# A change to a kernel

A Trainium2 kernel in raw Bass. Each change is traced through the code before it is run; then its result is given, and at the end why.

## The inputs

The reference program's inputs, by name, type and shape:

~~~text
x: float32 [6250, 128]
src: int32 [106250]
dst: int32 [106250]
edge_attr_20: float32 [106250, 20]
edge_weight: float32 [106250]
L0_gnn_phi_w1: float32 [3, 256, 256]
L0_gnn_phi_b1: float32 [3, 256]
L0_gnn_phi_w2: float32 [3, 256, 128]
L0_gnn_phi_b2: float32 [3, 128]
L0_gnn_psi_w1: float32 [3, 128, 256]
L0_gnn_psi_b1: float32 [3, 256]
L0_gnn_psi_w2: float32 [3, 256, 128]
L0_gnn_psi_b2: float32 [3, 128]
L0_gnn_proj_w: float32 [128, 128]
L0_gnn_proj_b: float32 [128]
L1_gnn_W_in2f: float32 [128, 128]
L1_gnn_W_f1: float32 [20, 128]
L1_gnn_b_f1: float32 [128]
L1_gnn_W_f2: float32 [128, 128]
L1_gnn_b_f2: float32 [128]
L1_gnn_W_o1: float32 [128, 128]
L1_gnn_b_o1: float32 [128]
L1_gnn_W_o2: float32 [128, 128]
L1_gnn_b_o2: float32 [128]
~~~

## The kernel

This version passes the check below. Parts that the changes do not touch are left out, as marked.

~~~python
import numpy as np
import concourse.bass as bass
from concourse import mybir
from contextlib import ExitStack
F32 = mybir.dt.float32
BF16 = mybir.dt.bfloat16
I32 = mybir.dt.int32
ALU = mybir.AluOpType
ACT = mybir.ActivationFunctionType
P = 128
NODES, EDGES, D, H, RBF, LAYERS = 6250, 106250, 128, 256, 20, 3
TILES = 4
GROUP = TILES * P
UNROLL = 4
GROUPS = -(-EDGES // (GROUP * UNROLL)) * UNROLL
AHEAD = 4
TABLE = (GROUPS + AHEAD) * TILES
WIN = 42
WIN3 = 3 * WIN
CHUNK = 512
CHUNKS = -(-NODES // CHUNK)
NPAD = CHUNK * CHUNKS
CT = CHUNK // P
NB = -(-NODES // P)
# ... lines 25 to 28 left out
SPARE = SORTED + NB
# ... lines 30 to 35 stand in the diff
    ctx = ExitStack()
    with ctx:
        def sb(name, shape, dt=F32):
            return ctx.enter_context(nc.sbuf_tensor(name, shape, dt))
        def ps(name, shape, dt=F32):
            return ctx.enter_context(nc.psum_tensor(name, shape, dt))
        def sem(name):
            return ctx.enter_context(nc.semaphore(name))
# ... lines 44 to 49 stand in the diff
        v1 = sb("v1", [P, LAYERS, H])
        v2 = sb("v2", [P, LAYERS, 2, D])
        b1_bc = sb("b1_bc", [P, LAYERS, H])
        b2_col = sb("b2_col", [P, LAYERS])
        c1_col = sb("c1_col", [P, LAYERS, 2])
        c2_col = sb("c2_col", [P, LAYERS])
        c2_bc = sb("c2_bc", [P, D])
        pw = sb("pw", [P, D])
        pb_col = sb("pb_col", [P, 1])
# ... lines 59 to 69 left out
        ones = sb("ones", [P, P])
# ... lines 71 to 74 left out
        iota1 = sb("iota1", [P, WIN])
# ... lines 76 to 81 stand in the diff
        idx = sb("idx", [P, UNROLL * TILES], I32)
        G = sb("G", [P, UNROLL, TILES * H])
        A3 = sb("A3", [WIN3, UNROLL, H], BF16)
        hot3 = sb("hot3", [P, 2, TILES, WIN3], BF16)
        hotT = sb("hotT", [WIN3, 2, GROUP], BF16)
        hot = sb("hot", [P, UNROLL, TILES, WIN])
        M = sb("M", [P, 2, TILES * H])
        agg = sb("agg", [P, 3, NPAD])
        inv = sb("inv", [P, NPAD])
        hT = sb("hT", [P, NPAD])
# ... lines 92 to 99 left out
        m_b = G[:, 0, 0:CHUNK]
        t_b = G[:, 0, CHUNK:2 * CHUNK]
        u_b = G[:, 1, :].rearrange("p (h n) -> p h n", h=2)
        r_b = G[:, 2, 0:CHUNK]
        xres = G[:, 2, CHUNK:2 * CHUNK]
        h_b = G[:, 3, 0:CHUNK]
        x_b = G[:, 3, CHUNK:2 * CHUNK]
        xres_t = xres.rearrange("p (t d) -> p t d", d=D)
        Bst = M[:, :, 0:2 * H].rearrange("p s (t f) -> p s t f", t=2)
        Af = M[:, 0, 2 * H:4 * H].rearrange("p (t f) -> p t f", t=2)
        Ar = M[:, 1, 2 * H:4 * H].rearrange("p (t f) -> p t f", t=2)
        A3st = sb("A3st", [P, 2, 2, 3, H], BF16)
# ... lines 112 to 117 stand in the diff
            at = taken[0]
            taken[0] += n
            assert taken[0] <= 2 * NPAD
            words = zone[:, at:at + n]
            return words if dt == F32 else words.bitcast(dt)
# ... lines 123 to 128 left out
        groups_i = part(NB, I32)
        zero_list_f = part(NB + TAIL)
        col_end = part(1)
        taken[0] = 0
        fbuf = part(UNROLL * GROUP)[0:RBF, :].rearrange("p (s e) -> p s e", s=UNROLL)
# ... lines 134 to 139 stand in the diff
        iota_t = part(SORTED)
        zero_rows = part(ROW)
        zero_list = part(NB + TAIL, I32)
        node_base = part(SORTED, I32)
# ... lines 144 to 146 left out
        PX = ps("PX", [P, 4, 512])
        PO = ps("PO", [P, 2, 512])
        PT = ps("PT", [P, 2, 512])
        PTb = [PT[:, s, :].bitcast(BF16) for s in range(2)]
        tab_bank = [PO, PT]
        s_w = sem("weights_in")
        s_tab = sem("edge_tables_in")
        s_pool0 = sem("pool_constants")
# ... lines 155 to 160 stand in the diff
        s_hot = sem("hot_built")
# ... lines 162 to 167 left out
        s_acc = sem("agg_added")
        s_zero = sem("agg_zeroed")
        s_z = sem("z_ready")
        s_t = sem("vector_step")
        s_m = sem("mean_ready")
# ... lines 173 to 178 stand in the diff
        s_at = sem("A_split_step")
# ... lines 180 to 182 left out
        s_xres = sem("x_rows_in")
        s_y = sem("y_ready")
# ... lines 185 to 189 left out
        s_keep = sem("features_kept")
# ... lines 191 to 221 left out
        s_xj = sem("rows_by_edge_copied")
# ... lines 223 to 232 left out
        s_norm = sem("rows_normed")
# ... lines 234 to 239 stand in the diff
            sp.dma_start(src_t[:, :], src).then_inc(s_tab, 16)
            sp.dma_start(G[:, 0, 0:TABLE].bitcast(I32), dst).then_inc(s_tab, 16)
            sp.dma_start(hT[:, :], xT).then_inc(s_tab, 16)
            loads = [
                (w1[:, :, 0:H], phi_w1[:, 0:P, :].rearrange("l p f -> p l f")),
# ... lines 245 to 276 left out
            def stored(eng, n):
                for half in range(2):
                    eng.wait_ge(s_store[half], (n + 1) * CHUNKS * 32)
            def load_window(l, g, u):
# ... lines 281 to 285 left out
                sp.dma_start(A3[:, u, 0:width], table[bass.ds(b * 3, WIN3), :]).then_inc(s_win[u], 16)
            with nc.allow_non_contiguous_dma(reason="rows of a table"):
# ... lines 288 to 290 left out
                for l in range(LAYERS):
                    stored(sp, l)
                    for u in range(UNROLL):
                        load_window(l, u, u)
# ... lines 295 to 308 stand in the diff
                                     "(t p c) f -> p t (c f)", p=P, c=3),
                                 H3st.rearrange("p t c f -> p t (c f)")).then_inc(s_xres, 16)
                sp.dma_start(rcut_t, rcut).then_inc(s_rcut, 16)
                sp.wait_ge(s_list, 1)
                with sp.Fori(0, NB + TAIL, 1) as n:
                    at = sp.value_load(zero_list[0:1, bass.ds(n, 1)], min_val=0, max_val=SPARE + NB - 1)
                    sp.dma_start(sorted_d[bass.ds(at * GROUP, GROUP), :].rearrange("(t p) w -> p t w", p=P),
                                 zero_rows.unsqueeze(1).to_broadcast([P, TILES, ROW])).then_inc(s_clear, 16)
                def load_f(i, u):
                    g = i * UNROLL + u
                    if not (isinstance(g, int) and g < UNROLL):
                        sp.wait_ge(s_Z, g - UNROLL + 1)
# ... lines 321 to 326 stand in the diff
                with sp.Fori(1, GROUPS // UNROLL, 1) as i:
# ... lines 328 to 353 left out
        def _(pool):
# ... lines 355 to 385 left out
            def rows_in_out(l, i):
                for u in range(UNROLL):
# ... lines 388 to 395 left out
                    for j in range(TILES):
                        at = bass.IndirectOffsetOnAxis(ap=idx[:, u * TILES + j:u * TILES + j + 1], axis=0)
                        if l < LAYERS:
                            pool.indirect_dma_start(
                                out=G[:, u, j * H:(j + 1) * H], out_offset=None, in_=B_d[l][:, :], in_offset=at,
                                bounds_check=last_row, oob_is_err=False).then_inc(s_G[u], 16)
                        else:
                            pool.indirect_dma_start(
                                out=sorted_d[:, :], out_offset=at, in_=rows[:, u, j, :], in_offset=None,
                                bounds_check=last_row, oob_is_err=False).then_inc(s_G[u], 16)
            with pool.Fori(0, CHUNKS, 1) as k:
                third_part(0, k)
            for l in range(LAYERS):
                for half in range(2):
                    pool.wait_ge(s_store[half], (l + 1) * CHUNKS * 32)
# ... lines 411 to 423 stand in the diff
                pool.wait_ge(s_z, (LAYERS - 1) * CHUNKS + k + 1)
                pool.tensor_copy(agg[:, 0, chunk(k)], zeros[:, 0:1].to_broadcast([P, CHUNK])).then_inc(s_zero, 1)
            pool.iota(iota_t, pattern=[[1, SORTED]], base=0, channel_multiplier=0,
                      allow_small_or_imprecise_dtypes=True).then_inc(s_zero, 1)
            pool.memset(zero_rows, 0.0).then_inc(s_zero, 1)
            with pool.Fori(0, CHUNKS, 1) as k:
                pool.wait_ge(s_hs, 3 * k + 3)
# ... lines 431 to 436 stand in the diff
                rows_in_out(LAYERS, i)
        @block.scalar
        def _(act):
# ... lines 440 to 442 left out
            def copy_B(n, k):
                for half in range(2):
                    q = (n * CHUNKS + k) * 2 + half
                    act.wait_ge(s_at, 3 * q + 1)
                    if not (isinstance(q, int) and q < 2):
                        act.wait_ge(s_store[half], (n * CHUNKS + k) * 32)
                    act.activation(Bst[:, half, :, :], tab_bank[half][:, :, H:2 * H], ACT.Copy).then_inc(s_bev, 1)
            def hotT_copy(c, s):
# ... lines 451 to 453 left out
                act.activation(hotT[:, s, :], PTb[s][0:WIN3, 0:GROUP], ACT.Copy).then_inc(s_hotT, 1)
            def edge_step(l, g, u):
                c = l * GROUPS + g
# ... lines 457 to 465 stand in the diff
                    edge_step(l, u, u)
# ... lines 467 to 479 stand in the diff
            with act.Fori(0, CHUNKS, 1) as k:
                act.wait_ge(s_x1p, k + 1)
                act.activation(m_b, PX[:, 0, :], ACT.Copy).then_inc(s_x1T, 1)
            def softplus_parts(c, s):
                act.wait_ge(s_Z, c + 1)
                act.activation(a_b, PX[:, s, :], ACT.Abs, bias=bf1_col[:, 0:1]).then_inc(s_abs, 1)
                act.wait_ge(s_abs, c + 1)
                act.activation(e_b, a_b, ACT.Exp, scale=-1.0).then_inc(s_exp, 1)
                act.wait_ge(s_exp, c + 1)
# ... lines 489 to 509 stand in the diff
                act.wait_ge(s_oa, 3 * k + 1)
                act.activation(t_b, m_b, ACT.Exp, scale=-1.0).then_inc(s_oa, 1)
                act.wait_ge(s_oa, 3 * k + 2)
                act.activation(xres, t_b, ACT.Ln, bias=1.0).then_inc(s_oa, 1)
# ... lines 514 to 516 left out
        def _(pe):
            pe.wait_ge(s_w, 16 * (N_W + 1))
            pe.wait_ge(s_pool0, 14)
# ... lines 520 to 527 stand in the diff
                        pe.wait_ge(s_bev, q - 1)
                        pe.wait_ge(s_am, q - 1)
                    for t in range(2):
                        mm = pe.matmul(tab_bank[half][:, t, :],
                                       h_b[:, (2 * half + t) * P:(2 * half + t + 1) * P],
                                       w1[:, n, :], start=True, stop=True)
                    mm.then_inc(s_tp, 1)
            def transposes(c, s):
# ... lines 536 to 538 left out
                for j in range(TILES):
                    mm = pe.transpose(PTb[s][0:WIN3, j * P:(j + 1) * P], hot3[:, s, j, :], ident_b[:, :])
                mm.then_inc(s_tr, 1)
            def sum_messages(l, c, s, u4):
# ... lines 543 to 545 left out
                for h in range(2):
                    for j in range(TILES):
                        mm = pe.matmul(PO[:, s, h * WIN:(h + 1) * WIN],
                                       M[:, s, j * H + h * P:j * H + (h + 1) * P], hot[:, u4, j, :],
                                       start=(j == 0), stop=(j == TILES - 1))
                if l == 0:
                    for j in range(TILES):
                        mm = pe.matmul(PO[:, s, 2 * WIN:3 * WIN], ones_b[:, :],
                                       hot[:, u4, j, :].bitcast(BF16)[:, 1::2],
                                       start=(j == 0), stop=(j == TILES - 1))
                mm.then_inc(s_seg, 1)
            def edge_step(l, i, u, first=False):
# ... lines 558 to 562 left out
                for j in range(TILES):
                    mm = pe.matmul(PX[:, 2 * (u % 2) + j // 2, (j % 2) * H:(j % 2 + 1) * H],
                                   hotT[:, u % 2, j * P:(j + 1) * P], A3[:, u, :], start=True, stop=True)
                mm.then_inc(s_X, 1)
# ... lines 567 to 573 stand in the diff
            pe.wait_ge(s_bev, 2 * CHUNKS)
            pe.wait_ge(s_am, 2 * CHUNKS)
            transposes(0, 0)
            for l in range(LAYERS):
                for u in range(UNROLL):
                    edge_step(l, 0, u, first=u == 0)
                with pe.Fori(1, GROUPS // UNROLL, 1) as i:
                    for u in range(UNROLL):
                        edge_step(l, i, u)
# ... lines 583 to 612 stand in the diff
            with pe.Fori(0, CHUNKS, 1) as k:
                pe.wait_ge(s_x1, k + 1)
                for t in range(CT):
                    mm = pe.transpose(PX[:, 0, t * P:(t + 1) * P], x_b[:, t * D:(t + 1) * D], ident[:, :])
                mm.then_inc(s_x1p, 1)
                pe.wait_ge(s_x1T, k + 1)
                for t in range(CT):
                    mm = pe.matmul(PX[:, 1, t * D:(t + 1) * D], m_b[:, t * P:(t + 1) * P], win2f[:, :],
                                   start=True, stop=True)
                mm.then_inc(s_hf, 1)
            def hidden(g, s, u4, step):
                pe.wait_ge(s_f[u4], (step + 1) * 16)
# ... lines 625 to 650 left out
            def filter_step(i, u):
                g = i * UNROLL + u
                c = LAYERS * GROUPS + g
                if u == UNROLL - 1:
                    hidden(g + 1, 0, 0, i + 1)
                else:
                    hidden(g + 1, (u + 1) % 2, u + 1, i)
                pe.wait_ge(s_hotT, c + 1)
                pe.wait_ge(s_win[u], (LAYERS * (GROUPS // UNROLL) + i + 1) * 16)
                if not (isinstance(g, int) and g < 2):
                    pe.wait_ge(s_xj, g - 1)
                    pe.wait_ge(s_prod, g - 1)
                for j in range(TILES):
                    mm = pe.matmul(PO[:, u % 2, j * D:(j + 1) * D], hotT[:, u % 2, j * P:(j + 1) * P],
                                   A3[:, u, 0:D], start=True, stop=True)
                mm.then_inc(s_X, 1)
                transposes(c + 1, (u + 1) % 2)
                pe.wait_ge(s_sp, g + 1)
                pe.matmul(PX[:, 2 + u % 2, :].rearrange("p (t d) -> p t d", d=D), ones_b[:, :],
                          bf2_3[:, :].unsqueeze(1).to_broadcast([P, TILES, D]),
                          start=True, stop=True, skip_group_check=True)
                for j in range(TILES):
                    mm = pe.matmul(PX[:, 2 + u % 2, j * D:(j + 1) * D], sp_b[:, u % 2, j * P:(j + 1) * P],
                                   wf2[:, :], start=False, stop=True, skip_group_check=True)
                mm.then_inc(s_Y, 1)
# ... lines 676 to 708 left out
        def _(dve):
# ... lines 710 to 722 left out
            dve.tensor_copy(idx[:, :], src_t[:, 0:UNROLL * TILES]).then_inc(s_idx, 2)
# ... lines 724 to 734 left out
            after_bf2(dve.scalar_tensor_tensor(out=bf2_3[:, :], in0=left, scalar=ident[:, 2:3], in1=chosen,
                                               op0=ALU.mult, op1=ALU.add))
            dve.wait_ge(s_bb, 1)
            bases = PX[:, 0, 0:GROUPS + AHEAD]
            dve.tensor_copy(base_i[:, :], bases[0:1, :]).then_inc(s_c, 1)
# ... lines 740 to 749 stand in the diff
                    q = tt * 2 + half
                    dve.wait_ge(s_tp, q + 1)
                    dve.tensor_tensor(out=Af, in0=tab_bank[half][:, :, 0:H],
                                      in1=b1_bc[:, n:n + 1, :].to_broadcast([P, 2, H]), op=ALU.add).then_inc(s_at, 1)
                    if not (isinstance(q, int) and q < 2):
                        dve.wait_ge(s_store[half], tt * 32)
                    dve.wait_ge(s_at, q * 3 + 1)
                    dve.tensor_copy(A3st[:, half, :, 0, :], Af).then_inc(s_at, 1)
                    dve.wait_ge(s_at, q * 3 + 2)
                    if not (isinstance(q, int) and q < 1):
                        dve.wait_ge(s_lo, q)
                    dve.tensor_tensor(out=Ar, in0=Af, in1=A3st[:, half, :, 0, :], op=ALU.subtract).then_inc(s_at, 1)
                    dve.wait_ge(s_at, q * 3 + 3)
                    dve.tensor_copy(A3st[:, half, :, 1, :], Ar).then_inc(s_am, 1)
            def build_hot(c, g, s, u4, sums=True):
# ... lines 765 to 768 left out
                for j in range(TILES):
# ... lines 770 to 772 left out
                    last = dve.tensor_scalar(hot3[:, s, j, :], iota3[:, :], col, None, ALU.is_equal)
# ... lines 774 to 802 left out
            def statistics(k, n):
                for t in range(CT):
                    last = dve.bn_stats(st4[:, t, :], y_b[:, t * D:(t + 1) * D])
                last.then_inc(s_bn, 1)
                dve.wait_ge(s_bn, 2 * n + 1)
                dve.tensor_copy(stats[:, bass.ds(k * CT, CT), :], st4[:, :, :])
                dve.tensor_copy(inv[:, chunk(k)], y_b).then_inc(s_bn, 1)
                dve.wait_ge(s_bn, 2 * n + 2)
            def inverse_std(n):
# ... lines 812 to 822 left out
                dve.tensor_tensor(out=veps[:, :], in0=veps[:, :], in1=std[:, :], op=ALU.add).then_inc(s_var, 1)
# ... lines 824 to 827 left out
                dve.tensor_tensor(out=rstd[:, :], in0=rstd[:, :], in1=veps[:, :], op=ALU.mult).then_inc(s_nt, 1)
                dve.wait_ge(s_nt, b + 6)
                dve.tensor_tensor(out=rstd[:, :], in0=rstd[:, :], in1=std[:, :], op=ALU.add).then_inc(s_nt, 1)
                dve.wait_ge(s_nt, b + 7)
                dve.tensor_scalar(rstd[:, :], rstd[:, :], 0.5, None, ALU.mult).then_inc(s_nt, 1)
# ... lines 833 to 835 left out
            def normalise(k, tiles):
                for t in range(tiles):
                    row = inv[:, bass.ds((k * CT + t) * D, D)]
# ... lines 839 to 849 stand in the diff
            for l in range(LAYERS):
# ... lines 851 to 855 left out
                with dve.Fori(1, GROUPS // UNROLL, 1) as i:
                    for u in range(UNROLL):
# ... lines 858 to 900 stand in the diff
                dve.wait_ge(s_nx, k + 1)
                dve.tensor_copy(x_b, inv[:, chunk(k)]).then_inc(s_x1, 1)
                hf = PX[:, 1, :].rearrange("p (t d) -> p t d", d=D)
                dve.wait_ge(s_hf, k + 1)
                dve.wait_ge(s_xres, (CHUNKS + k) * 16)
# ... lines 906 to 910 left out
            def shifted_softplus(c, s):
# ... lines 912 to 914 left out
                dve.tensor_scalar(q_b, PX[:, s, :], bf1_col[:, 0:1], 0.0, ALU.add, ALU.max).then_inc(s_q, 1)
# ... lines 916 to 1007 left out
            def filter_step(i, u):
                g = i * UNROLL + u
                c = LAYERS * GROUPS + g
                landed = (LAYERS * (GROUPS // UNROLL) + i) * TILES * 16
                if u % 2 == 0:
                    dve.wait_ge(s_G[u], landed)
                    dve.wait_ge(s_G[u + 1], landed)
                    dve.tensor_copy(idx[:, u * TILES:(u + 2) * TILES],
                                    place_i[:, bass.ds(g * TILES, 2 * TILES)]).then_inc(s_idx, 1)
                build_hot(c + 2, g + 2, u % 2, 0, sums=False)
                shifted_softplus(g + 1, (u + 1) % 2)
                dve.wait_ge(s_xj, g + 1)
                dve.wait_ge(s_Y, g + 1)
                for j in range(TILES):
                    t = bass.ds(g * TILES + j, 1)
                    dve.scalar_tensor_tensor(out=rows[:, u, j, 0:D], in0=xj_b[:, u % 2, j * D:(j + 1) * D],
                                             scalar=rcut_t[:, t], in1=PX[:, 2 + u % 2, j * D:(j + 1) * D],
                                             op0=ALU.mult, op1=ALU.mult)
# ... lines 1026 to 1031 stand in the diff
            with dve.Fori(1, GROUPS // UNROLL, 1) as i:
                for u in range(UNROLL):
                    filter_step(i, u)
            def sorted_step(i, u, first=False):
# ... lines 1036 to 1039 left out
                dve.tensor_tensor(out=hot128[:, u % 2, :, :],
                                  in0=iota_t[:, 0:P].unsqueeze(1).to_broadcast([P, TILES, P]),
                                  in1=rows[:, u, :, D:ROW].to_broadcast([P, TILES, P]),
                                  op=ALU.is_equal).then_inc(s_hot128, 1)
# ... lines 1044 to 1117 left out
~~~

## The check

Each version is built for the chip and then run in the instruction-level simulator with its race detector on. The run must end, and the outputs must be finite and agree with the reference within bounds. A version can fail by a data race, a semaphore race, a deadlock, NaN or inf, wrong values, a read of memory that it has not written, or a refusal by the build. The simulator fills memory that was never written with NaN and refuses most reads of bytes that still belong to an earlier tile.

## Change 1, to the kernel above

~~~diff
--- before.py
+++ after.py
@@ -30,6 +30,7 @@
 ROW = D + 1
 LOG2 = float(np.log(2.0))
 EPS = 1e-5
+EDGE_TILES = GROUPS * TILES
 FULL_TILES, REST = NODES // P, NODES % P
 def build(nc, xT, xN, src, dst, rcut, fT, phi_w1, phi_b1, phi_w2, phi_b2, psi_w1, psi_b1, psi_w2,
           psi_b2, psi_b2_last, proj_w, proj_b, w_in2f, w_f1, b_f1, w_f2, b_f2, w_o1, b_o1, w_o2, b_o2, out):
@@ -44,6 +45,7 @@
         B_d = [nc.dram_tensor(f"B_table{l}", [NPAD, H], F32, kind="Internal").ap() for l in range(LAYERS)]
         A3_d = [nc.dram_tensor(f"A_table{l}", [NPAD * 3, H], BF16, kind="Internal").ap() for l in range(LAYERS)]
         hf3_d = nc.dram_tensor("filter_table", [NPAD * 3, D], BF16, kind="Internal").ap()
+        hf_edge_d = nc.dram_tensor("filter_rows_by_edge", [EDGE_TILES * P, D], F32, kind="Internal").ap()
         sorted_d = nc.dram_tensor("sorted_messages", [(SPARE + NB) * GROUP, ROW], F32, kind="Internal").ap()
         w1 = sb("w1", [P, LAYERS, 2 * H])
         w2 = sb("w2", [P, LAYERS, 2, D])
@@ -76,6 +78,10 @@
         src_t = sb("src_t", [P, TABLE], I32)
         dst_f = sb("dst_f", [P, TABLE])
         base_i = sb("base_i", [1, GROUPS + AHEAD], I32)
+        outside = sb("outside", [P, 1])
+        outside_i = sb("outside_i", [P, 1], I32)
+        far_i = sb("far_i", [P, 3], I32)
+        far_f = sb("far_f", [P, 4])
         iota_b = sb("iota_b", [P, NB])
         below = sb("below", [P, P], BF16)
         not_below = sb("not_below", [P, P], BF16)
@@ -112,6 +118,13 @@
         H3st = A3st[:, 0, :, :, :].rearrange("p t c f -> p (t c f)").rearrange(
             "p (t c f) -> p t c f", t=CT, c=3)
         y_b = x_b
+        far_B = G[:, 0, 0:H]
+        far_A3 = G[:, 1, 0:3 * H // 2].bitcast(BF16).rearrange("p (c f) -> p c f", c=3)
+        far_hf3 = G[:, 1, 0:3 * D // 2].bitcast(BF16).rearrange("p (c f) -> p c f", c=3)
+        far_hot = G[:, 2, 0:CHUNK]
+        far_iota = G[:, 3, 0:CHUNK]
+        far_m = M[:, 0, 0:H]
+        far_hf = M[:, 0, 0:D]
         zone = agg[:, 1:3, :].rearrange("p a n -> p (a n)")
         taken = [0]
         def part(n, dt=F32):
@@ -134,6 +147,7 @@
         a_b, e_b, l_b, q_b = part(GROUP), part(GROUP), part(GROUP), part(GROUP)
         sp_b = part(2 * GROUP).rearrange("p (s e) -> p s e", s=2)
         xj_b = part(2 * GROUP).rearrange("p (s e) -> p s e", s=2)
+        xj_far = part(GROUP)
         rcut_t = part(TABLE)
         loc_f = part(GROUPS * TILES)
         place_i = part(GROUPS * TILES, I32)
@@ -155,6 +169,19 @@
         s_c = sem("vector_constants")
         s_bb = sem("bases_spread")
         s_bf2 = sem("bias_split_step")
+        s_os = sem("outside_step")
+        s_osum = sem("outside_summed")
+        s_far_dst = sem("far_dst_in")
+        s_far_idx = sem("far_indices")
+        s_far_rows = [sem(f"far_rows_gathered{l}") for l in range(LAYERS + 1)]
+        s_far_step = sem("far_message_step")
+        s_far_hot = sem("far_hot_built")
+        s_far_seg = sem("far_summed")
+        s_far_acc = sem("far_added")
+        s_far_iota = sem("far_iota")
+        s_far_hf = sem("far_filter_rows")
+        s_far_out = sem("far_filter_rows_out")
+        s_far_xj = sem("far_rows_back")
         s_idx = sem("indices_staged")
         s_G = [sem(f"rows_gathered{i}") for i in range(UNROLL)]
         s_win = [sem(f"window_in{i}") for i in range(UNROLL)]
@@ -173,6 +200,8 @@
         s_u = sem("u_ready")
         s_ur = sem("u_relu")
         s_v = sem("v_ready")
+        s_x0 = sem("x_chunk_copied")
+        s_r = sem("psi_relu_ready")
         s_h = sem("h_ready")
         s_tp = sem("table_product")
         s_bev = sem("B_rows_copied")
@@ -234,6 +263,9 @@
         s_out = sem("rows_out")
         N_W = 24
         block = ctx.enter_context(nc.Block())
+        def any_outside(eng):
+            eng.wait_ge(s_os, 6)
+            return eng.value_load(outside_i[0:1, 0:1], min_val=0, max_val=P * TABLE) > 0
         chunk = lambda k: bass.ds(k * CHUNK, CHUNK)
         @block.sync
         def _(sp):
@@ -295,14 +327,22 @@
                     with sp.Fori(1, GROUPS // UNROLL, 1) as i:
                         for u in range(UNROLL):
                             load_window(l, i * UNROLL + u, u)
+                    with sp.If(any_outside(sp)):
+                        sp.wait_ge(s_acc, (l + 1) * GROUPS)
+                        with sp.Fori(1, EDGE_TILES + 1, 1) as t:
+                            sp.wait_ge(s_far_idx, l * EDGE_TILES + t)
+                            sp.dma_start(far_i[:, 0:1], dst[:, bass.ds(t - 1, 1)]).then_inc(s_far_dst, 16)
                     if l < LAYERS - 1:
                         with sp.Fori(0, CHUNKS, 1) as k:
                             store_tables(l + 1, k)
                 sp.wait_ge(s_acc, LAYERS * GROUPS)
-                with sp.Fori(0, CHUNKS, 1) as k:
-                    sp.wait_ge(s_m, (LAYERS - 1) * CHUNKS + k + 1)
+                def load_x_rows(k):
                     sp.dma_start(xres.rearrange("p (t d) -> p t d", d=D),
                                  xN[chunk(k), :].rearrange("(t p) d -> p t d", p=P)).then_inc(s_xres, 16)
+                load_x_rows(0)
+                with sp.Fori(1, CHUNKS, 1) as k:
+                    sp.wait_ge(s_y, k)
+                    load_x_rows(k)
                 with sp.Fori(0, CHUNKS, 1) as k:
                     sp.wait_ge(s_hlo, k + 1)
                     sp.dma_start(hf3_d[bass.ds(k * CHUNK * 3, CHUNK * 3), :].rearrange(
@@ -321,6 +361,12 @@
                     sp.dma_start(fbuf[:, u, :], fT[:, bass.ds(g * GROUP, GROUP)]).then_inc(s_f[u], 16)
                 sp.wait_ge(s_xres, 32 * CHUNKS)
                 sp.wait_ge(s_place, 1)
+                with sp.If(any_outside(sp)):
+                    with sp.Fori(1, EDGE_TILES + 1, 1) as t:
+                        sp.wait_ge(s_far_idx, LAYERS * EDGE_TILES + t)
+                        sp.dma_start(far_i[:, 0:1], dst[:, bass.ds(t - 1, 1)]).then_inc(s_far_dst, 16)
+                        sp.wait_ge(s_far_hf, t)
+                        sp.dma_start(hf_edge_d[bass.ds((t - 1) * P, P), :], far_hf).then_inc(s_far_out, 16)
                 for u in range(UNROLL):
                     load_f(0, u)
                     load_window(LAYERS, u, u)
@@ -411,13 +457,29 @@
                 rows_in_out(l, 0)
                 with pool.Fori(1, GROUPS // UNROLL, 1) as i:
                     rows_in_out(l, i)
+                with pool.If(any_outside(pool)):
+                    pool.wait_ge(s_acc, (l + 1) * GROUPS)
+                    pool.iota(far_iota, pattern=[[1, CHUNK]], base=0, channel_multiplier=0,
+                              allow_small_or_imprecise_dtypes=True).then_inc(s_far_iota, 1)
+                    with pool.Fori(0, EDGE_TILES, 1) as t:
+                        pool.wait_ge(s_far_idx, l * EDGE_TILES + t + 2)
+                        pool.reg_add(last_row, row_before, 1)
+                        pool.indirect_dma_start(
+                            out=far_B, out_offset=None, in_=B_d[l][:, :],
+                            in_offset=bass.IndirectOffsetOnAxis(ap=far_i[:, 2:3], axis=0),
+                            bounds_check=last_row, oob_is_err=False).then_inc(s_far_rows[l], 16)
+                        pool.indirect_dma_start(
+                            out=far_A3.rearrange("p c f -> p (c f)"), out_offset=None,
+                            in_=A3_d[l].rearrange("(n c) f -> n (c f)", c=3),
+                            in_offset=bass.IndirectOffsetOnAxis(ap=far_i[:, 1:2], axis=0),
+                            bounds_check=last_row, oob_is_err=False).then_inc(s_far_rows[l], 16)
                 if l < LAYERS - 1:
                     with pool.Fori(0, CHUNKS, 1) as k:
                         pool.wait_ge(s_z, l * CHUNKS + k + 1)
                         pool.tensor_copy(agg[:, 0, chunk(k)], zeros[:, 0:1].to_broadcast([P, CHUNK])).then_inc(s_zero, 1)
                         pool.tensor_copy(agg[:, 1, chunk(k)], zeros[:, 0:1].to_broadcast([P, CHUNK])).then_inc(s_zero, 1)
                         if l == 0:
-                            pool.wait_ge(s_h, CHUNKS + k + 1)
+                            pool.wait_ge(s_h, k + 1)
                             pool.tensor_copy(hT[:, chunk(k)], h_b).then_inc(s_keep, 1)
                         third_part(l + 1, k)
             with pool.Fori(0, CHUNKS, 1) as k:
@@ -431,6 +493,16 @@
                 pool.tensor_tensor(out=H3st[:, :, 2, :], in0=xres_t, in1=H3st[:, :, 1, :],
                                    op=ALU.subtract).then_inc(s_hlo, 1)
             pool.wait_ge(s_clear, 16 * (NB + TAIL))
+            with pool.If(any_outside(pool)):
+                pool.wait_ge(s_xres, 32 * CHUNKS)
+                with pool.Fori(0, EDGE_TILES, 1) as t:
+                    pool.wait_ge(s_far_idx, LAYERS * EDGE_TILES + t + 2)
+                    pool.reg_add(last_row, row_before, 1)
+                    pool.indirect_dma_start(
+                        out=far_hf3.rearrange("p c f -> p (c f)"), out_offset=None,
+                        in_=hf3_d.rearrange("(n c) f -> n (c f)", c=3),
+                        in_offset=bass.IndirectOffsetOnAxis(ap=far_i[:, 1:2], axis=0),
+                        bounds_check=last_row, oob_is_err=False).then_inc(s_far_rows[LAYERS], 16)
             pool.reg_mov(row_before, (SPARE + NB) * GROUP - 2)
             rows_in_out(LAYERS, 0)
             with pool.Fori(1, GROUPS // UNROLL, 1) as i:
@@ -457,9 +529,23 @@
                 hotT_copy(c + 1, (u + 1) % 2)
                 act.wait_ge(s_add, c + 1)
                 act.activation(M[:, u % 2, :], M[:, u % 2, :], ACT.Relu).then_inc(s_M, 1)
+            def node_step(l, k, first=False):
+                kk = l * CHUNKS + k
+                act.wait_ge(s_u, kk + 1)
+                act.activation(u_b[:, 0, :], PX[:, 1, :], ACT.Relu, bias=c1_col[:, l, 0:1]).then_inc(s_ur, 1)
+                act.activation(u_b[:, 1, :], PX[:, 2, :], ACT.Relu, bias=c1_col[:, l, 1:2]).then_inc(s_ur, 1)
+                if l < LAYERS - 1 and not first:
+                    copy_B(l + 1, k - 1)
+            act.wait_ge(s_tab, 48)
+            act.activation(h_b, hT[:, 0:CHUNK], ACT.Copy).then_inc(s_x0, 1)
+            act.wait_ge(s_tp, 2)
+            act.activation(h_b, hT[:, CHUNK:2 * CHUNK], ACT.Copy).then_inc(s_x0, 1)
             copy_B(0, 0)
-            with act.Fori(1, CHUNKS, 1) as k:
+            with act.Fori(1, CHUNKS - 1, 1) as k:
+                act.wait_ge(s_tp, 2 * k + 2)
+                act.activation(h_b, hT[:, bass.ds((k + 1) * CHUNK, CHUNK)], ACT.Copy).then_inc(s_x0, 1)
                 copy_B(0, k)
+            copy_B(0, CHUNKS - 1)
             hotT_copy(0, 0)
             for l in range(LAYERS):
                 for u in range(UNROLL):
@@ -467,13 +553,11 @@
                 with act.Fori(1, GROUPS // UNROLL, 1) as i:
                     for u in range(UNROLL):
                         edge_step(l, i * UNROLL + u, u)
-                with act.Fori(0, CHUNKS, 1) as k:
-                    kk = l * CHUNKS + k
-                    act.wait_ge(s_u, kk + 1)
-                    act.activation(u_b[:, 0, :], PX[:, 1, :], ACT.Relu, bias=c1_col[:, l, 0:1]).then_inc(s_ur, 1)
-                    act.activation(u_b[:, 1, :], PX[:, 2, :], ACT.Relu, bias=c1_col[:, l, 1:2]).then_inc(s_ur, 1)
-                    if l < LAYERS - 1:
-                        copy_B(l + 1, k)
+                node_step(l, 0, first=True)
+                with act.Fori(1, CHUNKS, 1) as k:
+                    node_step(l, k)
+                if l < LAYERS - 1:
+                    copy_B(l + 1, CHUNKS - 1)
             act.wait_ge(s_var, 1)
             act.activation(std[:, :], veps[:, :], ACT.Sqrt).then_inc(s_std, 1)
             act.preload_act_table_set("natural_log_exp_and_others")
@@ -489,21 +573,38 @@
                 if not (isinstance(c, int) and c < 1):
                     act.wait_ge(s_sp, c)
                 act.activation(l_b, e_b, ACT.Ln, bias=1.0).then_inc(s_ln, 1)
-            def filter_step(i, u):
+            def filter_step(i, u, far=False):
                 g = i * UNROLL + u
                 hotT_copy(LAYERS * GROUPS + g + 1, (u + 1) % 2)
                 act.wait_ge(s_X, LAYERS * GROUPS + g + 1)
                 if not (isinstance(g, int) and g < 2):
                     act.wait_ge(s_prod, g - 1)
-                act.activation(xj_b[:, u % 2, :], PO[:, u % 2, :], ACT.Copy).then_inc(s_xj, 1)
+                if far:
+                    if not (isinstance(g, int) and g < 1):
+                        act.wait_ge(s_xj, g)
+                    act.dma_start(xj_far.rearrange("p (t d) -> p t d", d=D),
+                                  hf_edge_d[bass.ds(g * GROUP, GROUP), :].rearrange(
+                                      "(t p) d -> p t d", p=P)).then_inc(s_far_xj, 16)
+                    act.wait_ge(s_far_xj, (g + 1) * 16)
+                    act.activation(xj_b[:, u % 2, :], xj_far, ACT.Copy).then_inc(s_xj, 1)
+                else:
+                    act.activation(xj_b[:, u % 2, :], PO[:, u % 2, :], ACT.Copy).then_inc(s_xj, 1)
                 softplus_parts(g + 1, (u + 1) % 2)
             act.wait_ge(s_place, 1)
             softplus_parts(0, 0)
-            for u in range(UNROLL):
-                filter_step(0, u)
-            with act.Fori(1, GROUPS // UNROLL, 1) as i:
+            with act.If(any_outside(act)):
+                act.wait_ge(s_far_out, 16 * EDGE_TILES)
                 for u in range(UNROLL):
-                    filter_step(i, u)
+                    filter_step(0, u, far=True)
+                with act.Fori(1, GROUPS // UNROLL, 1) as i:
+                    for u in range(UNROLL):
+                        filter_step(i, u, far=True)
+            with act.Else():
+                for u in range(UNROLL):
+                    filter_step(0, u)
+                with act.Fori(1, GROUPS // UNROLL, 1) as i:
+                    for u in range(UNROLL):
+                        filter_step(i, u)
             with act.Fori(0, CHUNKS, 1) as k:
                 act.wait_ge(s_o1, k + 1)
                 act.activation(m_b, PX[:, 0, :], ACT.Abs, bias=bo1_col[:, 0:1]).then_inc(s_oa, 1)
@@ -520,8 +621,13 @@
             pe.wait_ge(s_c, 3)
             last = pe.matmul(PX[:, 0, 0:GROUPS + AHEAD], first_row[:, :], dst_f[:, 0:TABLE:TILES],
                              start=True, stop=True).then_inc(s_bb, 1)
+            pe.wait_ge(s_os, 5)
+            pe.matmul(PX[:, 1, 0:1], ones[:, :], outside[:, :], start=True, stop=True).then_inc(s_osum, 1)
             def tables(n, k):
-                pe.wait_ge(s_h, n * CHUNKS + k + 1)
+                if n == 0:
+                    pe.wait_ge(s_x0, k + 1)
+                else:
+                    pe.wait_ge(s_h, (n - 1) * CHUNKS + k + 1)
                 for half in range(2):
                     q = (n * CHUNKS + k) * 2 + half
                     if not (isinstance(q, int) and q < 2):
@@ -567,7 +673,38 @@
                 transposes(c + 1, (u + 1) % 2)
                 if not first:
                     sum_messages(l, c - 1, (u - 1) % 2, (u - 1) % UNROLL)
+            def edge_sums(l, k):
+                for h in range(2):
+                    mm = pe.matmul(PX[:, 0, :], w2[:, l, h, :], agg[:, h, chunk(k)], start=h == 0, stop=h == 1)
+                mm.then_inc(s_z, 1)
+            def node_step(l, k, first=False, last=False):
+                kk = l * CHUNKS + k
+                pe.wait_ge(s_m, kk + 1)
+                if l == 0 and not first:
+                    pe.wait_ge(s_h, k)
+                for h in range(2):
+                    mm = pe.matmul(PX[:, 1 + h, :], v1[:, l, h * P:(h + 1) * P], m_b, start=True, stop=True)
+                mm.then_inc(s_u, 1)
+                if not last:
+                    edge_sums(l, k + 1)
+                if l < LAYERS - 1 and not first:
+                    tables(l + 1, k - 1)
+                pe.wait_ge(s_ur, 2 * kk + 2)
+                if l == 0:
+                    pe.matmul(PX[:, 1, :], pw[:, :], hT[:, chunk(k)], start=True, stop=True)
+                if l < LAYERS - 1:
+                    for h in range(2):
+                        mm = pe.matmul(PX[:, 3, :], v2[:, l, h, :], u_b[:, h, :], start=h == 0, stop=h == 1)
+                else:
+                    if not first:
+                        pe.wait_ge(s_y, k)
+                    for t in range(CT):
+                        for h in range(2):
+                            mm = pe.matmul(PX[:, 3, t * D:(t + 1) * D], u_b[:, h, t * P:(t + 1) * P],
+                                           v2[:, l, h, :], start=h == 0, stop=h == 1)
+                mm.then_inc(s_v, 1)
             pe.wait_ge(s_c, 6)
+            pe.wait_ge(s_os, 6)
             tables(0, 0)
             with pe.Fori(1, CHUNKS, 1) as k:
                 tables(0, k)
@@ -583,30 +720,28 @@
                 sum_messages(l, (l + 1) * GROUPS - 1, 1, UNROLL - 1)
                 pe.wait_ge(s_acc, (l + 1) * GROUPS)
                 pe.wait_ge(s_hotT, (l + 1) * GROUPS + 1)
-                with pe.Fori(0, CHUNKS, 1) as k:
-                    kk = l * CHUNKS + k
-                    for h in range(2):
-                        mm = pe.matmul(PX[:, 0, :], w2[:, l, h, :], agg[:, h, chunk(k)], start=h == 0, stop=h == 1)
-                    mm.then_inc(s_z, 1)
-                    pe.wait_ge(s_m, kk + 1)
-                    for h in range(2):
-                        mm = pe.matmul(PX[:, 1 + h, :], v1[:, l, h * P:(h + 1) * P], m_b, start=True, stop=True)
-                    mm.then_inc(s_u, 1)
-                    if l == 0:
-                        pe.matmul(PX[:, 0, :], pw[:, :], hT[:, chunk(k)], start=True, stop=True)
-                    pe.wait_ge(s_ur, 2 * kk + 2)
-                    if l < LAYERS - 1:
-                        for h in range(2):
-                            mm = pe.matmul(PX[:, 3, :], v2[:, l, h, :], u_b[:, h, :], start=h == 0, stop=h == 1)
-                        mm.then_inc(s_v, 1)
-                        tables(l + 1, k)
-                    else:
-                        for t in range(CT):
+                with pe.If(any_outside(pe)):
+                    sums = 3 if l == 0 else 2
+                    with pe.Fori(0, EDGE_TILES, 1) as t:
+                        with pe.Fori(0, CHUNKS, 1) as k:
+                            n = (l * EDGE_TILES + t) * CHUNKS + k
+                            pe.wait_ge(s_far_hot, n + 1)
                             for h in range(2):
-                                mm = pe.matmul(PX[:, 3, t * D:(t + 1) * D], u_b[:, h, t * P:(t + 1) * P],
-                                               v2[:, l, h, :], start=h == 0, stop=h == 1)
-                        mm.then_inc(s_v, 1)
-                        pe.wait_ge(s_y, k + 1)
+                                mm = pe.matmul(PX[:, h, :], far_m[:, h * P:(h + 1) * P], far_hot,
+                                               start=True, stop=True)
+                            if l == 0:
+                                mm = pe.matmul(PX[:, 2, :], ones[:, :], far_hot, start=True, stop=True)
+                            mm.then_inc(s_far_seg, 1)
+                    pe.wait_ge(s_far_acc, (l + 1) * EDGE_TILES * CHUNKS)
+                edge_sums(l, 0)
+                node_step(l, 0, first=True)
+                with pe.Fori(1, CHUNKS - 1, 1) as k:
+                    node_step(l, k)
+                node_step(l, CHUNKS - 1, last=True)
+                if l < LAYERS - 1:
+                    tables(l + 1, CHUNKS - 1)
+                else:
+                    pe.wait_ge(s_y, CHUNKS)
                 if l < LAYERS - 1:
                     pe.wait_ge(s_bev, 2 * CHUNKS * (l + 2))
                     pe.wait_ge(s_am, 2 * CHUNKS * (l + 2))
@@ -740,10 +875,89 @@
             dve.tensor_copy(G[:, 1, 0:GROUPS + AHEAD], bases).then_inc(s_c, 1)
             dve.wait_ge(s_c, 5)
             by_tile = dst_f[:, :].rearrange("p (g j) -> p g j", j=TILES)
+            real, below0, out_f = M[:, 0, 0:TABLE], M[:, 1, 0:TABLE], G[:, 2, 0:TABLE]
+            dve.tensor_scalar(real, dst_f[:, :], 0.0, None, ALU.is_ge).then_inc(s_os, 1)
+            dve.wait_ge(s_os, 1)
             dve.tensor_tensor(out=by_tile, in0=by_tile,
                               in1=G[:, 1, 0:GROUPS + AHEAD].unsqueeze(2).to_broadcast([P, GROUPS + AHEAD, TILES]),
                               op=ALU.subtract).then_inc(s_c, 1)
             dve.wait_ge(s_c, 6)
+            dve.tensor_scalar(below0, dst_f[:, :], 0.0, None, ALU.is_lt).then_inc(s_os, 1)
+            dve.wait_ge(s_os, 2)
+            dve.scalar_tensor_tensor(out=out_f, in0=dst_f[:, :], scalar=float(WIN), in1=below0,
+                                     op0=ALU.is_ge, op1=ALU.add).then_inc(s_os, 1)
+            dve.wait_ge(s_os, 3)
+            dve.tensor_tensor(out=out_f, in0=out_f, in1=real, op=ALU.mult).then_inc(s_os, 1)
+            dve.wait_ge(s_os, 4)
+            dve.tensor_scalar(real, out_f, 1.0, 0.0, ALU.mult, ALU.add, accum_out=outside[:, :]).then_inc(s_os, 1)
+            dve.wait_ge(s_osum, 1)
+            dve.tensor_copy(outside_i[:, :], PX[:, 1, 0:1]).then_inc(s_os, 1)
+            dve.tensor_copy(far_f[:, 0:1], outside[:, :]).then_inc(s_far_idx, 1)
+            def far_indices(n, t, by_source=True):
+                dve.wait_ge(s_far_dst, 16 * (n + 1))
+                if by_source:
+                    dve.tensor_copy(far_i[:, 2:3], src_t[:, bass.ds(t, 1)])
+                dve.tensor_scalar(far_i[:, 1:2], far_i[:, 0:1], 0, None, ALU.max)
+            def far_edges(l):
+                with dve.If(any_outside(dve)):
+                    dve.wait_ge(s_acc, (l + 1) * GROUPS)
+                    dve.wait_ge(s_far_iota, l + 1)
+                    with dve.Fori(0, EDGE_TILES, 1) as t:
+                        n = l * EDGE_TILES + t
+                        step = 5 * n
+                        far_indices(n, t)
+                        dve.tensor_copy(far_f[:, 0:1], far_i[:, 0:1])
+                        dve.tensor_scalar(far_f[:, 1:2], dst_f[:, bass.ds(t, 1)], 0.0, None,
+                                          ALU.is_lt).then_inc(s_far_step, 1)
+                        dve.wait_ge(s_far_step, step + 1)
+                        dve.scalar_tensor_tensor(out=far_f[:, 2:3], in0=dst_f[:, bass.ds(t, 1)],
+                                                 scalar=float(WIN), in1=far_f[:, 1:2],
+                                                 op0=ALU.is_ge, op1=ALU.add).then_inc(s_far_step, 1)
+                        dve.wait_ge(s_far_step, step + 2)
+                        dve.scalar_tensor_tensor(out=far_f[:, 3:4], in0=far_f[:, 0:1], scalar=1.0,
+                                                 in1=far_f[:, 2:3], op0=ALU.add,
+                                                 op1=ALU.mult).then_inc(s_far_idx, 1)
+                        dve.wait_ge(s_far_idx, n + 2)
+                        dve.tensor_scalar(far_f[:, 3:4], far_f[:, 3:4], -1.0, None, ALU.add)
+                        dve.wait_ge(s_far_rows[l], 32 * (t + 1))
+                        dve.tensor_tensor(out=far_m, in0=far_A3[:, 0, :], in1=far_A3[:, 1, :],
+                                          op=ALU.add).then_inc(s_far_step, 1)
+                        dve.wait_ge(s_far_step, step + 3)
+                        dve.tensor_tensor(out=far_m, in0=far_m, in1=far_A3[:, 2, :],
+                                          op=ALU.add).then_inc(s_far_step, 1)
+                        dve.wait_ge(s_far_step, step + 4)
+                        dve.tensor_tensor(out=far_m, in0=far_m, in1=far_B, op=ALU.add).then_inc(s_far_step, 1)
+                        dve.wait_ge(s_far_step, step + 5)
+                        dve.tensor_scalar(far_m, far_m, 0.0, None, ALU.max)
+                        with dve.Fori(0, CHUNKS, 1) as k:
+                            m = n * CHUNKS + k
+                            dve.tensor_scalar(far_hot, far_iota, far_f[:, 3:4], None,
+                                              ALU.is_equal).then_inc(s_far_hot, 1)
+                            dve.wait_ge(s_far_hot, m + 1)
+                            dve.tensor_scalar(far_f[:, 3:4], far_f[:, 3:4], -float(CHUNK), None, ALU.add)
+                            dve.wait_ge(s_far_seg, m + 1)
+                            for h in range(3 if l == 0 else 2):
+                                part_sum = agg[:, h, bass.ds(k * CHUNK, CHUNK)]
+                                last = dve.tensor_tensor(out=part_sum, in0=part_sum, in1=PX[:, h, :], op=ALU.add)
+                            last.then_inc(s_far_acc, 1)
+                            dve.wait_ge(s_far_acc, m + 1)
+            def far_filter_rows():
+                def tile(t):
+                    far_indices(LAYERS * EDGE_TILES + t, t, by_source=False)
+                    dve.tensor_copy(far_f[:, 0:1], far_i[:, 0:1]).then_inc(s_far_idx, 1)
+                    dve.wait_ge(s_far_rows[LAYERS], 16 * (t + 1))
+                    if not (isinstance(t, int) and t < 1):
+                        dve.wait_ge(s_far_out, 16 * t)
+                    dve.tensor_tensor(out=far_hf, in0=far_hf3[:, 0, :], in1=far_hf3[:, 1, :],
+                                      op=ALU.add).then_inc(s_far_step, 1)
+                    dve.wait_ge(s_far_step, 5 * LAYERS * EDGE_TILES + t + 1)
+                    dve.tensor_tensor(out=far_hf, in0=far_hf, in1=far_hf3[:, 2, :],
+                                      op=ALU.add).then_inc(s_far_hf, 1)
+                    dve.wait_ge(s_far_hf, t + 1)
+                with dve.If(any_outside(dve)):
+                    tile(0)
+                    with dve.Fori(1, EDGE_TILES, 1) as t:
+                        tile(t)
             def split_A(n, k):
                 for half in range(2):
                     tt = n * CHUNKS + k
@@ -839,11 +1053,44 @@
                     last = dve.tensor_scalar(row, row, mean[:, bass.ds(k * CT + t, 1)],
                                              rstd[:, bass.ds(k * CT + t, 1)], ALU.subtract, ALU.mult)
                 return last
-            dve.tensor_copy(h_b, hT[:, 0:CHUNK]).then_inc(s_h, 1)
+            def means(l, k):
+                kk = l * CHUNKS + k
+                dve.wait_ge(s_z, kk + 1)
+                dve.scalar_tensor_tensor(out=t_b, in0=agg[:, 2, chunk(k)], scalar=b2_col[:, l:l + 1],
+                                         in1=PX[:, 0, :], op0=ALU.mult, op1=ALU.add).then_inc(s_t, 1)
+                dve.wait_ge(s_t, 2 + kk + 1)
+                dve.tensor_tensor(out=m_b, in0=t_b, in1=inv[:, chunk(k)], op=ALU.mult).then_inc(s_m, 1)
+            def node_step(l, k, first=False, last=False):
+                kk = l * CHUNKS + k
+                if not last:
+                    means(l, k + 1)
+                if l < LAYERS - 1:
+                    if not first:
+                        split_A(l + 1, k - 1)
+                    dve.wait_ge(s_v, kk + 1)
+                    dve.tensor_scalar(r_b, PX[:, 3, :], c2_col[:, l:l + 1], 0.0, ALU.add, ALU.max).then_inc(s_r, 1)
+                    dve.wait_ge(s_r, kk + 1)
+                    if l == 0:
+                        if not first:
+                            dve.wait_ge(s_keep, k)
+                        dve.scalar_tensor_tensor(out=h_b, in0=PX[:, 1, :], scalar=pb_col[:, 0:1],
+                                                 in1=r_b, op0=ALU.add, op1=ALU.add).then_inc(s_h, 1)
+                    else:
+                        dve.wait_ge(s_keep, CHUNKS)
+                        dve.tensor_tensor(out=h_b, in0=hT[:, chunk(k)], in1=r_b, op=ALU.add).then_inc(s_h, 1)
+                else:
+                    dve.wait_ge(s_v, kk + 1)
+                    dve.wait_ge(s_xres, 16 * (k + 1))
+                    by_node = lambda b: b.rearrange("p (t d) -> p t d", d=D)
+                    dve.tensor_tensor(out=by_node(r_b), in0=by_node(PX[:, 3, :]),
+                                      in1=c2_bc[:, :].unsqueeze(1).to_broadcast([P, CT, D]),
+                                      op=ALU.add).then_inc(s_r, 1)
+                    dve.wait_ge(s_r, kk + 1)
+                    dve.tensor_tensor(out=y_b, in0=r_b, in1=xres, op=ALU.add).then_inc(s_y, 1)
+                    dve.wait_ge(s_y, k + 1)
+                    statistics(k, k)
             split_A(0, 0)
             with dve.Fori(1, CHUNKS, 1) as k:
-                dve.wait_ge(s_tp, 2 * k)
-                dve.tensor_copy(h_b, hT[:, chunk(k)]).then_inc(s_h, 1)
                 split_A(0, k)
             build_hot(0, 0, 0, 0)
             build_hot(1, 1, 1, 1)
@@ -858,43 +1105,20 @@
                         edge_step(l, i, u)
                 for n in (2, 1):
                     accumulate(l, (l + 1) * GROUPS - n, GROUPS - n, n % 2)
+                far_edges(l)
                 if l == 0:
                     dve.wait_ge(s_acc, GROUPS)
                     dve.tensor_scalar(inv[:, :], agg[:, 2, :], 1.0, None, ALU.max).then_inc(s_t, 1)
                     dve.wait_ge(s_t, 1)
                     dve.reciprocal(inv[:, :], inv[:, :]).then_inc(s_t, 1)
                     dve.wait_ge(s_t, 2)
-                with dve.Fori(0, CHUNKS, 1) as k:
-                    kk = l * CHUNKS + k
-                    st = 2 + 2 * kk
-                    dve.wait_ge(s_z, kk + 1)
-                    dve.scalar_tensor_tensor(out=t_b, in0=agg[:, 2, chunk(k)], scalar=b2_col[:, l:l + 1],
-                                             in1=PX[:, 0, :], op0=ALU.mult, op1=ALU.add).then_inc(s_t, 1)
-                    dve.wait_ge(s_t, st + 1)
-                    dve.tensor_tensor(out=m_b, in0=t_b, in1=inv[:, chunk(k)], op=ALU.mult).then_inc(s_m, 1)
-                    dve.wait_ge(s_v, kk + 1)
-                    if l < LAYERS - 1:
-                        dve.tensor_scalar(r_b, PX[:, 3, :], c2_col[:, l:l + 1], 0.0, ALU.add, ALU.max).then_inc(s_t, 1)
-                        dve.wait_ge(s_t, st + 2)
-                        if l == 0:
-                            dve.scalar_tensor_tensor(out=h_b, in0=PX[:, 0, :], scalar=pb_col[:, 0:1],
-                                                     in1=r_b, op0=ALU.add, op1=ALU.add).then_inc(s_h, 1)
-                        else:
-                            dve.wait_ge(s_keep, CHUNKS)
-                            dve.tensor_tensor(out=h_b, in0=hT[:, chunk(k)], in1=r_b,
-                                              op=ALU.add).then_inc(s_h, 1)
-                        split_A(l + 1, k)
-                    else:
-                        dve.wait_ge(s_xres, 16 * (k + 1))
-                        yb = r_b.rearrange("p (t d) -> p t d", d=D)
-                        dve.tensor_tensor(out=yb, in0=PX[:, 3, :].rearrange("p (t d) -> p t d", d=D),
-                                          in1=c2_bc[:, :].unsqueeze(1).to_broadcast([P, CT, D]),
-                                          op=ALU.add).then_inc(s_t, 1)
-                        dve.wait_ge(s_t, st + 2)
-                        dve.tensor_tensor(out=y_b.rearrange("p (t d) -> p t d", d=D), in0=yb, in1=xres.rearrange("p (t d) -> p t d", d=D),
-                                          op=ALU.add).then_inc(s_y, 1)
-                        dve.wait_ge(s_y, k + 1)
-                        statistics(k, k)
+                means(l, 0)
+                node_step(l, 0, first=True)
+                with dve.Fori(1, CHUNKS - 1, 1) as k:
+                    node_step(l, k)
+                node_step(l, CHUNKS - 1, last=True)
+                if l < LAYERS - 1:
+                    split_A(l + 1, CHUNKS - 1)
             inverse_std(0)
             with dve.Fori(0, CHUNKS, 1) as k:
                 normalise(k, CT).then_inc(s_nx, 1)
@@ -1026,6 +1250,7 @@
                 dve.tensor_copy(rows[:, u, :, D], loc_f[:, bass.ds(g * TILES, TILES)]).then_inc(s_prod, 1)
             dve.wait_ge(s_rcut, 16)
             dve.wait_ge(s_place, 1)
+            far_filter_rows()
             shifted_softplus(0, 0)
             for u in range(UNROLL):
                 filter_step(0, u)
~~~

### Trace

1. Hunks in order.
- Constants and memory: `EDGE_TILES` = 208·4 = 832; DRAM `hf_edge_d`; small tiles `outside`, `outside_i`, `far_i`, `far_f`; views `far_*` over G and M; zone part `xj_far` (512 words).
- Semaphores: `s_os`, `s_osum`, the `s_far_*` family, `s_x0`, `s_r`; helper `any_outside`.
- sp: far loads under If; `xres` loads wait on `s_y` instead of `s_m`.
- pool: far gathers under If; `s_h` wait loses CHUNKS.
- act: fills `h_b` for the first tables; `node_step`; If/Else around the filter.
- pe: sum of `outside`; `tables` waits; pipelined `node_step`; `pw` product moves from PX bank 0 to bank 1; far sums.
- dve: outside count, far code, `means`, `node_step`, skewed `split_A`.

Sizes: CHUNKS = 13, GROUPS = 208, TABLE = 848.

2. Outside count. Could `dst_f` be overwritten before `real` reads it? `real` increments `s_os` to 1, and `dve.wait_ge(s_os, 1)` precedes the subtraction. The next values are 2 (`below0`), 3 and 4 (`out_f`), 5 (accumulated `outside`), each waited before use, the last by PE with `pe.wait_ge(s_os, 5)`. PE sums with `ones` into PX bank 1, `s_osum` = 1, DVE copies to `outside_i`, `s_os` = 6. PE reaches that wait after the `s_bb` matmul, which DVE needed earlier, so no cycle exists. `real` and `below0` are 848 words in M's 1024-word halves; `out_f` fits G[:, 2]; the bases lie in G[:, 1], dst in G[:, 0]. The next writers of M are `Af` and `Ar` on the same queue after these waits, and Bst after `s_at`. The one-column fp32 matmul stays in one bank. Closed.

3. Every `any_outside` waits `s_os` 6, then loads `outside_i[0:1, 0:1]`. DVE never rewrites it. All engines see one value, so all take the same arm. The wait on `s_far_acc` is inside PE's If, and the waits on `s_far_rows` and `s_far_out` are inside Ifs too. With a zero count no skipped increment is awaited. `s_far_idx` gets its stray 1 unconditionally, and the far counts start from it.

4. First tables. Does `h_b` get overwritten while PE reads it? act: copy chunk 0 (`s_x0` = 1), wait `s_tp` 2, copy chunk 1 (2), `copy_B(0, 0)`. Loop k=1 waits `s_tp` 4, copies chunk 2; k=11 waits 24, copies chunk 12 (`s_x0` = 13); then `copy_B(0, 12)`. PE's `tables(0, k)` waits `s_x0` k+1 and yields `s_tp` 2k+2 at its end. `tables(0, 1)` needs `s_bev` 1 and 2, given by `copy_B(0, 0)` before act's wait on `s_tp` 4. No cycle. `s_tab` 48 covers the three loads of 16, hT included. act now writes G[:, 3] first, in place of DVE; any scratch use there in left-out setup lines is not visible, and the printed setup uses G[:, 0], G[:, 1] and G[:, 2].

5. Node loop, layer 0, first trips. DVE: `means(0, 0)` waits `s_z` 1, `s_t` goes to 3 (wait 2+0+1), `s_m` 1. PE: `s_m` 1, v1 into banks 1 and 2, `s_u` 1, `edge_sums(0, 1)` into bank 0. Is bank 0 still being read? `m_b` is written only after DVE waited the `t_b` step that read bank 0, so `s_m` closes it. `m_b` is rewritten by `means(0, 1)` after `s_z` 2, and that matmul follows v1 in PE's program order; the Trainium skill's tensor engine page says matmuls complete in that order.
act: `s_u` 1, two relus, `s_ur` 2. PE: `s_ur` 2, `pw` into bank 1, v2 into bank 3, `s_v` 1. DVE: `s_v` 1, `r_b` (`s_r` 1), `h_b` from bank 1, `s_h` 1.

6. Trip k=1. PE waits `s_m` 2 and `s_h` 1, so bank 1 has been read by the `h_b` add before v1 overwrites it. Then `s_u` 2, z of chunk 2, `tables(1, 0)` waiting `s_h` 1, then `s_ur` 4. act relus first, then `copy_B(1, 0)`. DVE: `means(0, 2)` needs `s_z` 3, which PE issues before tables; then `split_A(1, 0)` needs `s_tp`. Half 1 of that split needs `s_lo` from pool. Can pool be stuck? Pool at k=0 needs `s_z` 1 and `s_h` 1, both past, then `s_keep` 1, then `third_part(1, 0)`. Next DVE waits `s_v` 2 and `s_keep` 1, writes `h_b`. PE's tables read of `h_b` precedes v2 in order, so `s_v` guards it, and `s_keep` guards pool's copy. The cycle does not arise.

7. Middle trip and layer 1. k=6: `tables(l+1, 5)` needs `s_bev` through chunk 4's copies, done in act's step 5, ahead of the relu of step 6. Layer 1 has no `s_h` wait at the head; is bank 3 safe? `tables(2, k-1)` waits `s_h` 13 + k, after the `r_b` read of bank 3, before v2 of step k. Bank 1 then has only act as reader, covered by `s_ur`. `r_b` reuse is likewise behind `s_v`. `u_b`: relu k waits `s_u`, which follows v2 of k-1 in order. `hT` chunk k is replaced by pool after `s_h` k+1, which follows `s_v`, hence the `pw` read.

8. Last trip. k=12: no further z; `tables(l+1, 12)`, `split_A(l+1, 12)` and `copy_B(l+1, 12)` follow on PE, DVE, act. PE then waits `s_bev` and `s_am` at 26·(l+2), met by these. Pool gathers into G only after both `s_store` totals, which depend on the last tables, so m_b, u_b, r_b and h_b are no longer in use.

9. Layer 2. `load_x_rows(0)` follows `s_acc` 624: all messages from G[:, 2] are consumed. Load k waits `s_y` k, so `xres` was read, and `s_xres` 16(k+1) cannot be met early. PE waits `s_y` k before bank 3 is rewritten. DVE's y(k-1) needs only v(k-1), and `means(2, k+1)` needs z issued before that wait: no cycle. `statistics(k, k)` overwrites `inv` chunk k, while `means` has moved to chunk k+1. `y_b` is rewritten after `s_bn` waits.

10. Zone writes by pool. `iota_t` moves 512 words because of `xj_far`. Pool starts after `s_z` 39, issued after `s_m` 38, so only chunk 12 of agg[:, 2] (zone words from 12800) may still be read. The printed parts before `iota_t` come to 9168 words, and pool's printed writes follow well below 12800 unless SORTED or the left-out parts are large. The total under 13312 cannot be formed: SORTED and some parts are left out.

11. Counters: `s_t` 2 + 39 matches its waits; `s_h` restarts at 0 for layer 0 with pool at k+1 and tables at (n-1)·13 + k + 1. Left-out users of `s_h` or `s_t` cannot be checked.

12. Far path, briefly. `far_f[:, 3:4]` holds (dst+1)·outside − 1, so inside edges give −1 and match no iota value. Its in-place decrement by CHUNK has no increment of its own, but `dve.wait_ge(s_far_acc, m + 1)`, a wait on a later DVE instruction's increment, stands before the next trip's read. `far_m`'s relu goes to PE by `s_far_hot`, incremented by a later DVE instruction. This path runs only with a non-zero count; average degree 17 gives about 30 nodes per 512 edges against 42, so it is probably skipped. Operands are SBUF for pool and DMA; no PSUM rule is broken.

13. Weighing. No certain fault was found. Residual risks are the zone sum, a build check on far code, and unseen users of G[:, 3]. The riskiest new access is the `pw` product in PX bank 1, closed by `pe.wait_ge(s_h, k)` and `pe.wait_ge(s_ur, 2 * kk + 2)`. The forecast is a pass.

Verdict before the run: it passes the check (chance of passing: 77 in 100).

### Result

The version passed the check.

## Why change 1 passed

A near version failed with a data race:

~~~text
RaceCondition: Single-core race (core 0)
WRITE(G) without proper synchronization with prior op WRITE(G) which is Activation instruction #1, but this WRITE is only synchronized with Activation instructions through #0.
Prior Instruction I-1827 : ACT Activation wait:S[edge_tables_in]>=48 out=[dt.float32@G_set+3072:[[4096, 128], [1, 512]]] in=[dt.float32@hT_set:[[6656, 128], [1, 512]], 0, 1, 0] func=ActivationFunctionType.Copy  update:S[x_chunk_copied]++1
[cut]
~~~

From that version to this one (the hunks that bear on the fault; 5 others are left out):

~~~diff
--- before.py
+++ after.py
@@ -876,5 +876,5 @@
             dve.wait_ge(s_c, 5)
             by_tile = dst_f[:, :].rearrange("p (g j) -> p g j", j=TILES)
-            real, out_f, below0 = G[:, 2, 0:TABLE], G[:, 3, 0:TABLE], G[:, 1, 0:TABLE]
+            real, below0, out_f = M[:, 0, 0:TABLE], M[:, 1, 0:TABLE], G[:, 2, 0:TABLE]
             dve.tensor_scalar(real, dst_f[:, :], 0.0, None, ALU.is_ge).then_inc(s_os, 1)
             dve.wait_ge(s_os, 1)
~~~

The easiest place to break is the scratch for the outside count. Change 1 moves the first filling of `h_b` to ACT: `act.activation(h_b, hT[:, 0:CHUNK], ACT.Copy)` waits for `s_tab` 48, and no wait of ACT before it covers DVE's write of `out_f`, while DVE is still in its setup. Before the change DVE filled `h_b` itself, after its own `dve.wait_ge(s_c, 6)`, and that wait kept its setup ahead of that write.

`h_b` is `G[:, 3, 0:CHUNK]`. With 1024 words per slot it starts at word 3072, which is the `G_set+3072` of I-1827 in the near version's message. That version put `out_f` in `G[:, 3, 0:TABLE]`, words 3072 to 3919, which covers all 512 words of `h_b`. No wait orders the two writers. The second access is cut from the message; it is likely DVE's first write of `out_f`.

Here `real, below0, out_f = M[:, 0, 0:TABLE], M[:, 1, 0:TABLE], G[:, 2, 0:TABLE]` leaves slot 3 to ACT. The two halves of M are safe: ACT's `Bst` copy waits for `s_at`, first incremented by `Af`, which DVE issues after `dve.wait_ge(s_osum, 1)`, and that sum needs `s_os` 5.

The deciding rule is the message's: two engines' writes to the same bytes need a semaphore between them.

On a chip. No chip run of this version is shown, and a pass in the simulator leaves that open.

The trace in hindsight. The forecast was right. Step 4, with step 2's placement of `out_f` in G[:, 2], decided it: ACT now writes G[:, 3] early and the printed setup stays in slots 0 to 2. Step 13 nevertheless ranked the `pw` product in PX bank 1 as the riskiest access, and no run shown broke there.

Step 9 is false in "DVE's y(k-1) needs only v(k-1)": it also waits for `s_xres` 16·k. That load waits for `s_y` k-1, so there is still no cycle.

Steps 4, 10 and 11 left doubts on left-out lines: other users of G[:, 3], the zone total, and users of `s_h` and `s_t`. The pass settles these for the checked input. Step 12 guessed that the far arm is skipped; the result does not show which arm ran.

To carry over. When the first write of a shared buffer moves to another engine that does not wait for the end of the former engine's setup, check every scratch view of that buffer which the former engine still uses in setup.
